# A change to a kernel

A Trainium2 kernel in raw Bass. Each change is traced through the code before it is run; then its result is given, and at the end why.

## The inputs

From the reference program:

~~~python
kernel_name = 'mk_decoder_preln_d1_seqx_r8_6ef2df'
~~~

The reference program's inputs, by name, type and shape:

~~~text
x: float32 [8, 256, 128]
ctx_1024: float32 [8, 1601, 128]
mask_Bx1x1xS2_ff0: float32 [8, 1, 1, 1601]
L0_attn_Wq: float32 [128, 128]
L0_attn_Wk: float32 [128, 128]
L0_attn_Wv: float32 [128, 128]
L0_attn_Wo: float32 [128, 128]
L0_attn_rel_emb: float32 [32, 16]
L0_xattn_cq_w: float32 [128, 128]
L0_xattn_cq_b: float32 [128]
L0_xattn_ck_w: float32 [128, 128]
L0_xattn_ck_b: float32 [128]
L0_xattn_cv_w: float32 [128, 128]
L0_xattn_cv_b: float32 [128]
L0_xattn_co_w: float32 [128, 128]
L0_xattn_co_b: float32 [128]
L0_xattn_co_g: float32 [128]
L0_xattn_co_be: float32 [128]
L0_xattn_sq_w: float32 [128, 128]
L0_xattn_sq_b: float32 [128]
L0_xattn_sk_w: float32 [128, 128]
L0_xattn_sk_b: float32 [128]
L0_xattn_sv_w: float32 [128, 128]
L0_xattn_sv_b: float32 [128]
L0_xattn_so_w: float32 [128, 128]
L0_xattn_so_b: float32 [128]
L0_xattn_so_g: float32 [128]
L0_xattn_so_be: float32 [128]
L0_xattn_fi_w: float32 [128, 512]
L0_xattn_fi_b: float32 [512]
L0_xattn_fo_w: float32 [512, 128]
L0_xattn_fo_b: float32 [128]
L0_xattn_fo_g: float32 [128]
L0_xattn_fo_be: float32 [128]
L0_ffn_w_gate: float32 [128, 8]
L0_ffn_w_gate_up: float32 [8, 128, 1024]
L0_ffn_w_down: float32 [8, 512, 128]
~~~

## The kernel

This version passes the check below. Parts that the changes do not touch are left out, as marked.

~~~python
import numpy as np
import concourse.bass as bass
from concourse import mybir
from contextlib import ExitStack
F32 = mybir.dt.float32
F32R = mybir.dt.float32r
BF16 = mybir.dt.bfloat16
U32 = mybir.dt.uint32
I32 = mybir.dt.int32
ALU = mybir.AluOpType
ACT = mybir.ActivationFunctionType
AX = mybir.AxisListType
B, S, D = 8, 256, 128
H, HD = 16, 8
NCTX = 1601
TOK = B * S
NT = TOK // 128
QT = S // 128
PAIRS = H // 2
HALF, ROW_TERMS, ROW_MASK = 64, 3, 51
SELF_ROWS, CROSS_ROWS = 51, 54
SLOT_Q, SLOT_K = (2, 1, 0), (1, 2, 0)
# ... lines 23 to 37 left out
LAST_BATCH = B - 1
# ... lines 39 to 44 left out
def head_selector():
    sel = np.zeros((128, 2, 2, 32), np.float32)
    for c in range(4):
        for parity in range(2):
            row = 2 * HD * parity + HD * (c % 2)
# ... lines 50 to 53 left out
class Build:
    def __init__(self, nc, ins, out):
        self.nc, self.ins, self.out = nc, ins, out
        self.stack = ExitStack()
        self.names = 0
        self.sems = []
    def sb(self, name, shape, dt=F32, stack=None):
        self.names += 1
        return (stack or self.stack).enter_context(self.nc.sbuf_tensor(f"{name}_{self.names}", shape, dt))
    def sem(self, name, stack):
        self.names += 1
        if not self.sems:
            stack.callback(self.clear)
        self.sems.append(self.nc.alloc_semaphore(f"{name}_{self.names}"))
        return self.sems[-1]
# ... lines 69 to 81 left out
    k.CAT = k.sb("CAT", [128, TOK])
# ... lines 83 to 97 left out
    k.HALF = k.sb("HALF", [128, NT])
# ... lines 99 to 120 left out
def split_parts(eng, ns, sem, base, parts, x):
    ns.tensor_copy(parts[0], x).then_inc(sem, 1)
    eng.wait_ge(sem, base + 1)
    split_lower(eng, ns, sem, base + 1, parts, x)
def split_lower(eng, ns, sem, base, parts, x):
    ns.tensor_tensor(x, x, parts[0], ALU.subtract).then_inc(sem, 1)
    eng.wait_ge(sem, base + 1)
    ns.tensor_copy(parts[1], x).then_inc(sem, 1)
    eng.wait_ge(sem, base + 2)
    ns.tensor_tensor(parts[2], x, parts[1], ALU.subtract).then_inc(sem, 1)
def load_queries(k, sp, n, c, sem, pairs=slice(0, PAIRS)):
    load_terms(k, sp, k.dQ[n], k.QP, RUNS_Q, c, sem, pairs)
def load_keys(k, sp, n, c, sem, pairs=slice(0, PAIRS)):
    load_terms(k, sp, k.dK[n], k.KP, RUNS_K, c, sem, pairs)
def load_terms(k, sp, dram, rows, runs, c, sem, pairs):
    tokens = slice(512 * c, 512 * (c + 1))
    for s in range(2):
        r = HALF * s + ROW_TERMS
        for first, places in runs:
            sp.dma_start(rows[r:r + HD * places, pairs, tokens],
                         dram.ap()[s, HD * first:HD * (first + places), pairs, tokens]).then_inc(sem, 16)
            r += HD * places
def store_terms(sp, dram, parts, c, sem):
    for s in range(2):
        sp.dma_start(dram.ap()[s].rearrange("(a d) p n -> (d p) a n", a=3)[:, :, 512 * c:512 * (c + 1)],
                     parts[HALF * s:HALF * (s + 1), :, 512 * c:512 * (c + 1)]).then_inc(sem, 16)
# ... lines 147 to 152 stand in the diff
            for j in range(4):
                last = k.nc.tensor.matmul(bank[32 * j:32 * j + 32, S * kind:S * (kind + 1)], k.SEL[:, kind, parity, :],
                                          slot_of(PAIRS * b + 2 * j + parity), start=(parity == 0), stop=(parity == 1),
                                          skip_group_check=True)
    return last
def join_and_measure(k, v, g, out, projected, other, sems):
    added, stats, meanvar, eps_added = sems
    nc, four = k.nc, slice(4 * g, 4 * g + 4)
    nc.vector.tensor_tensor(out[:, four, :], projected.rearrange("p (t d) -> p t d", t=4), other[:, four, :],
                            ALU.add).then_inc(added, 1)
# ... lines 163 to 169 left out
    nc.vector.tensor_scalar(k.RSTD[:, four], k.MV[:, four, 1], EPS, None, ALU.add).then_inc(eps_added, 1)
def root(k, pl, g, eps_added, rstd):
    four = slice(4 * g, 4 * g + 4)
    pl.wait_ge(eps_added, g + 1)
    k.nc.gpsimd.tensor_tensor(k.RSTD[:, four], k.RSTD[:, four], k.HALF[:, four], ALU.pow).then_inc(rstd, 1)
class Front:
# ... lines 176 to 179 left out
    def __init__(self, k, st):
        self.k = k
        late = k.LATE
        self.RAW = late[:, 0:512].rearrange("p (w n) -> p w n", w=4)
        self.QKW = late[:, 512:1024].rearrange("p (w n) -> p w n", w=4)
        self.HOT = late[0:NBUCKET, 1024:1024 + NREL]
        self.F = late[0:H, 1536:1536 + NREL]
        self.ANTI = late[:, 2048:2176]
        self.MASK = late[:, 2176:2176 + MASK_COLS + MASK_REST]
        self.EMB = late[0:NBUCKET, 2288:2288 + H]
        self.XF = k.CAT[:, :].rearrange("p (i n) -> p i n", i=4)
        self.BROW = k.sb("brow", [1, 8, D], stack=st)
        self.PROW = k.sb("prow", [1, 8, D], stack=st)
        self.REST = k.sb("rest", [H, NREL], stack=st)
        self.FPARTS = k.sb("fparts", [H, 3, NREL], BF16, stack=st)
        self.MPARTS = k.sb("mparts", [128, 3, MASK_COLS + MASK_REST], BF16, stack=st)
        self.PARTS = k.sb("parts", [128, 2, 3, TOK], BF16, stack=st)
        def sem(n):
            return k.sem(n, st)
        self.x_in = [sem(f"x_in{g}") for g in range(4)]
        self.weights_in, self.table_in, self.anti_in, self.late_in = (sem(n) for n in
                                                                      ("weights_in", "table_in", "anti_in", "late_in"))
        self.last_in = sem("last_in")
        self.rows_set, self.mask_cleared, self.weights_turned = sem("rows_set"), sem("mask_cleared"), sem("weights_turned")
        self.wqk_set, self.wvo_set, self.table, self.table_taken = (sem(n) for n in
                                                                    ("wqk_set", "wvo_set", "table", "table_taken"))
        self.stats, self.meanvar, self.eps_added, self.rstd = (sem(n) for n in ("stats", "meanvar", "eps_added", "rstd"))
        self.normed, self.turned, self.taken = sem("normed"), sem("turned"), sem("taken")
        self.projected, self.copied = sem("projected"), sem("copied")
        self.split = [sem("split_v"), sem("split_pool")]
        self.ones_set, self.v_ready, self.v_taken = sem("ones_set"), sem("v_ready"), sem("v_taken")
        self.half_set, self.cast, self.rows_ordered = sem("half_set"), sem("cast"), sem("rows_ordered")
        self.flip_set = sem("flip_set")
        self.cols_made, self.cols_taken = sem("cols_made"), sem("cols_taken")
        self.table_split, self.mask_split, self.weights_ordered = sem("table_split"), sem("mask_split"), sem("weights_ordered")
        self.tables_stored, self.mask_stored, self.mask_placed = sem("tables_stored"), sem("mask_stored"), sem("mask_placed")
        self.stored = [sem(f"stored{c}") for c in range(4)]
        self.first_in, self.rest_in = sem("first_in"), sem("rest_in")
        self.bias_in = [sem(f"bias_in{i}") for i in range(len(self.GROUPS))]
# ... lines 219 to 264 left out
    def scalar(self, act):
        k, nc, I = self.k, self.k.nc, self.k.ins
# ... lines 267 to 279 left out
        def take_projected(i):
            what, c = self.ITEMS[i]
            act.wait_ge(self.projected, i + 1)
            if i >= 4:
                act.wait_ge(self.split[0], 3 * self.TURN[i - 4])
# ... lines 285 to 316 left out
    def vector(self, v):
        k, nc = self.k, self.k.nc
        nc.vector.memset(self.MASK[:, MASK_COLS:], 0.0).then_inc(self.mask_cleared, 1)
        def measure(g):
# ... lines 321 to 327 left out
            nc.vector.tensor_scalar(k.RSTD[:, 4 * g:4 * g + 4], k.MV[:, 4 * g:4 * g + 4, 1], EPS, None,
                                    ALU.add).then_inc(self.eps_added, 1)
        def normalise(g):
            v.wait_ge(self.rstd, g + 1)
            for t in range(4 * g, 4 * g + 4):
                nc.vector.tensor_scalar(k.Y[:, t, :], k.X[:, t, :], k.MV[:, t, 0:1], k.RSTD[:, t:t + 1],
                                        ALU.subtract, ALU.mult).then_inc(self.normed, 1)
# ... lines 335 to 359 left out
    def split_item(self, eng, ns, i):
        what, c = self.ITEMS[i]
        eng.wait_ge(self.copied, i + 1)
# ... lines 363 to 365 left out
    def gpsimd(self, pl):
        k, nc = self.k, self.k.nc
        def find_root(g):
            four = slice(4 * g, 4 * g + 4)
            pl.wait_ge(self.eps_added, g + 1)
            nc.gpsimd.tensor_tensor(k.RSTD[:, four], k.RSTD[:, four], k.HALF[:, four], ALU.pow).then_inc(self.rstd, 1)
        nc.gpsimd.memset(k.HALF[:, :], -0.5).then_inc(self.half_set, 1)
# ... lines 373 to 375 left out
        pl.wait_ge(self.split[0], 6)
# ... lines 377 to 386 left out
    def wait_for_tables(self, eng, p):
        for n, pairs in enumerate(self.GROUPS):
            if p in pairs:
                eng.wait_ge(self.bias_in[n], 64)
    def scratch_free(self, eng):
        eng.wait_ge(self.weights_ordered, 1)
        eng.wait_ge(self.mask_split, 4)
        eng.wait_ge(self.tables_stored, 32)
    def store_item(self, eng, i):
        what, c = self.ITEMS[i]
        eng.wait_ge(self.split[self.OWNER[i]], 3 * self.TURN[i])
        store_terms(eng, (self.k.dQ if what == "q" else self.k.dK)[0], self.PARTS[:, int(what == "k"), :, :], c,
                    self.stored[c])
    def sync(self, sp, qk_in):
        k, I = self.k, self.k.ins
# ... lines 402 to 405 left out
        for s in range(2):
            sp.dma_start(k.QP[HALF * s:HALF * s + 3, :, :].bitcast(F32), zeros(k, [3, PAIRS])).then_inc(self.rows_set, 16)
            sp.dma_start(k.KP[HALF * s:HALF * s + 3, :, :].bitcast(F32),
                         zeros(k, [3, PAIRS], ones=True)).then_inc(self.rows_set, 16)
# ... lines 410 to 438 left out
        early, late = slice(0, PAIRS // 2), slice(PAIRS // 2, PAIRS)
# ... lines 440 to 462 left out
        sp.wait_ge(self.mask_stored, 32)
        for b in range(B):
# ... lines 465 to 470 stand in the diff
    ITEMS = [(what, c) for c in range(4) for what in "qk"]
    OWNER = [int(c > 0) for what, c in ITEMS]
    TURN = [1, 2] + list(range(1, 7))
    def __init__(self, k, st):
        self.k = k
        self.HS = k.sb("HS", [128, NT, D], stack=st)
        self.XF = k.sb("xf", [128, 8, 512], stack=st)
        self.PARTS = k.sb("parts", [128, 2, 3, TOK], BF16, stack=st)
        def sem(n):
            return k.sem(n, st)
        self.projected, self.added, self.stats, self.meanvar = (sem(n) for n in ("projected", "added", "stats", "meanvar"))
        self.eps_added, self.rstd, self.scaled, self.done = (sem(n) for n in ("eps_added", "rstd", "scaled", "done"))
        self.turned, self.taken, self.made, self.copied = (sem(n) for n in ("turned", "taken", "made", "copied"))
        self.split = [sem("split_v"), sem("split_pool")]
        self.ones_set, self.v_ready, self.v_taken = sem("ones_set"), sem("v_ready"), sem("v_taken")
        self.rows_set = sem("rows_set")
        self.stored = [sem(f"stored{c}") for c in range(4)]
        self.first_in, self.rest_in = sem("first_in"), sem("rest_in")
    def tensor(self, pe):
# ... lines 490 to 500 left out
            nc.tensor.matmul(k.RING[4 + i % 4], k.WQK[:, WQ["S"] + (what == "k"), :], k.XT[:, 512 * c:512 * (c + 1)],
                             start=True, stop=True).then_inc(self.made, 1)
        output(0)
        output(1)
        for g in range(4):
            pe.wait_ge(self.done, g + 1)
# ... lines 507 to 540 left out
    def vector(self, v):
        k, nc, HS = self.k, self.k.nc, self.HS
        def join(g):
            v.wait_ge(self.projected, g + 1)
            join_and_measure(k, v, g, HS, k.RING[g % 2], k.Y, (self.added, self.stats, self.meanvar, self.eps_added))
        def normalise(g):
            for t in range(4 * g, 4 * g + 4):
                nc.vector.scalar_tensor_tensor(out=HS[:, t, :], in0=HS[:, t, :], scalar=k.MV[:, t, 0:1],
                                               in1=k.ROWS[:, ROW["co_g"], :], op0=ALU.subtract,
                                               op1=ALU.mult).then_inc(self.scaled, 1)
# ... lines 551 to 555 left out
            last.then_inc(self.done, 1)
# ... lines 557 to 574 left out
    def split_item(self, eng, ns, i):
        what, c = self.ITEMS[i]
        eng.wait_ge(self.copied, i + 1)
# ... lines 578 to 580 left out
    def gpsimd(self, pl):
        k, nc = self.k, self.k.nc
        nc.gpsimd.memset(k.VPS[:, :, :, HD:HD + 1], 1.0).then_inc(self.ones_set, 1)
        for g in range(4):
            root(k, pl, g, self.eps_added, self.rstd)
        pl.wait_ge(self.done, 4)
        for i in range(2, 8):
            self.split_item(pl, nc.gpsimd, i)
    def prepare(self, i):
        k = self.k
        x, row, four = (k.Y, "so_b", slice(4 * i, 4 * i + 4)) if i < 4 else (k.X, "fo_be", slice(4 * i - 16, 4 * i - 12))
        k.nc.gpsimd.tensor_tensor(x[:, four, :], x[:, four, :],
                                  k.ROWS[:, ROW[row]:ROW[row] + 1, :].broadcast_to([128, 4, D]), ALU.add)
    def store_item(self, sp, i):
        what, c = self.ITEMS[i]
        sp.wait_ge(self.split[self.OWNER[i]], 3 * self.TURN[i])
        store_terms(sp, (self.k.dQ if what == "q" else self.k.dK)[2], self.PARTS[:, int(what == "k"), :, :], c,
                    self.stored[c])
    def sync(self, sp, qk_in):
        k = self.k
        for s in range(2):
            sp.dma_start(k.QP[HALF * s:HALF * s + 3, :, :].bitcast(F32), zeros(k, [3, PAIRS])).then_inc(self.rows_set, 16)
# ... lines 603 to 605 left out
        for pairs, done in ((slice(0, PAIRS // 2), self.first_in), (slice(PAIRS // 2, PAIRS), self.rest_in)):
            load_keys(k, sp, 2, 0, done, pairs)
            load_queries(k, sp, 2, 0, done, pairs)
        for c in range(1, 4):
            self.store_item(sp, 2 * c)
            self.store_item(sp, 2 * c + 1)
# ... lines 612 to 617 stand in the diff
    UNITS, PER_BATCH = B * PAIRS // 2, PAIRS // 2
    GRAIN, PM, SCORE = [k.BANK[0], k.BANK[1], k.PX], k.BANK[2], k.BANK[3:6]
    QK_LOADS = 16 * 2 * (len(RUNS_Q) + len(RUNS_K))
    NO = 5
# ... lines 622 to 635 stand in the diff
    run(pe_plan, {"g": lambda u, i: turns.append(("g", 4 * u + i)), "c": lambda b, i: turns.append(("c", b))})
    turn = {x: n for n, x in enumerate(turns)}
    def grain_bank(what, n):
        return GRAIN[turn[what, n] % 3]
    with ExitStack() as st:
        xt = k.XT[:, :].rearrange("p (r n) -> p r n", r=4)
        if bias:
            y = k.Y[:, :, :].rearrange("p (r t) d -> p r (t d)", r=4)
            more = [k.LATE[:, 2 * S * i:2 * S * (i + 1)] for i in range(NO - 1)]
# ... lines 645 to 648 left out
        own = k.sb("OT", [128, 2 * S], stack=st)
        PT = [xt[:, i, :] for i in range(4)] + [y[:, i, :] for i in range(4)]
        OT = more + [own[:, :]]
        MG = k.sb("MG", [128, 3, 2, 2, QT], stack=st)
        MN = k.sb("MN", [128, 3, 2, 2, QT], stack=st)
        MP = k.sb("MP", [128, 3, 8, 3], BF16, stack=st)
# ... lines 655 to 658 left out
        def sem(n):
            return k.sem(n, st)
        grain_made, grain_read, neg_ready, max_split = (sem(n) for n in
                                                        ("grain_made", "grain_read", "neg_ready", "max_split"))
        m_turned, m_rows, s_ready, exp_done = sem("m_turned"), sem("m_rows"), sem("s_ready"), sem("exp_done")
        m_rows_second = sem("m_rows_second")
        pv_done, o_read, sums_turned = sem("pv_done"), sem("o_read"), sem("sums_turned")
        rec_done, sums_done = sem("rec_done"), sem("sums_done")
# ... lines 667 to 672 stand in the diff
        def copy_maxima(copy, eng, u, heads, done):
            b, p = batch_of(2 * u)
            eng.wait_ge(m_turned, u + 1)
            for s in heads:
                rows = slice(HALF * s, HALF * s + 3)
                last = copy(k.QP[rows, p:p + 2, b * S:(b + 1) * S],
                            PM[:, :].bitcast(BF16)[rows, 0:2 * S].rearrange("r (j n) -> r j n", j=2))
            last.then_inc(done, 1)
        @block.tensor
        def _(pe):
# ... lines 683 to 692 stand in the diff
            def wait_for_grain(u, i):
                b, p = batch_of(2 * u + i // 2)
                bank = take_bank("g", 4 * u + i)
                if n_first(u, i):
                    pe.wait_ge(front.first_in if u == 0 else front.rest_in, QK_LOADS)
# ... lines 698 to 700 left out
            def n_first(u, i):
                return i == 0 and u in (0, PER_BATCH // 2)
# ... lines 703 to 714 left out
            def scores(u, i):
                n, s = 4 * u + i, i % 2
                b, p = batch_of(2 * u + i // 2)
                if bias and b == 0 and s == 0:
                    front.wait_for_tables(pe, p)
# ... lines 720 to 728 left out
                ahead = wait_for_grain(u + 2, i) if u + 2 < UNITS else None
# ... lines 730 to 742 left out
            def values(u, i):
# ... lines 744 to 746 left out
                else:
                    pe.wait_ge(o_read, u)
# ... lines 749 to 772 left out
            def batch_sums(b, i):
                pe.wait_ge(o_read, PER_BATCH * (b + 1))
                head_sums(k, take_bank("c", b), ot, b).then_inc(sums_turned, 1)
# ... lines 776 to 778 left out
        def _(act):
# ... lines 780 to 784 left out
                nc.scalar.activation(PT[n % 8], SCORE[n % 3][:, :], ACT.Exp).then_inc(exp_done, 1)
            def read_sums(u, i):
                act.wait_ge(pv_done, u + 1)
# ... lines 788 to 794 stand in the diff
            run(act_plan, {"s": exponentials, "o": read_sums,
                           "m": lambda u, i: copy_maxima(nc.scalar.copy, act, u, heads, m_rows)})
        @block.vector
        def _(v):
            front.vector(v)
            nc.vector.memset(k.PO[:, :], 0.0).then_inc(psum_cleared, 1)
            def maxima(u, i):
                n, j, s = 4 * u + i, i // 2, 1 - i % 2
                p = (2 * u + j) % PAIRS
                if bias and u < PER_BATCH and i % 2 == 0:
                    front.wait_for_tables(v, p)
# ... lines 806 to 810 left out
                if bias and n >= 2:
                    v.wait_ge(grain_read, n - 1)
                v.wait_ge(grain_made, n + 1)
                bank = grain_bank("g", n)
                if bias:
                    nc.vector.memset(TOUCH[0:1, n % 2:n % 2 + 1], 0.0)
                    for q in range(QT):
                        last = nc.vector.tensor_tensor_reduce(
                            out=JUNK[:, 2 * (n % 2) + q, :], in0=bank[:, S * q:S * (q + 1)],
                            in1=k.UQ[:, 2 * p + s, 128 * q:128 * q + S][:, ::-1], scale=1.0, scalar=-3.0e38,
                            op0=ALU.add, op1=ALU.max, accum_out=MG[:, u % 3, j, s, q:q + 1])
                    last.then_inc(grain_read, 1)
                else:
                    nc.vector.tensor_reduce(MN[:, u % 3, j, s, :], bank[:, :].rearrange("p (q n) -> p q n", q=QT),
                                            AX.X, ALU.max, negate=True).then_inc(grain_read, 1)
            def negate(u, i):
                v.wait_ge(grain_read, 4 * u + 4)
                if u >= 3:
                    v.wait_ge(max_split, 4 * (u - 2))
                nc.vector.tensor_scalar(MN[:, u % 3, :, :, :], MG[:, u % 3, :, :, :], -1.0, None,
# ... lines 831 to 844 stand in the diff
                actions["m"] = lambda u, i: copy_maxima(nc.vector.tensor_copy, v, u, (1,), m_rows_second)
            run(dve_plan, actions)
        @block.gpsimd
        def _(pl):
            front.gpsimd(pl)
            nc.gpsimd.memset(ZERO[:, :], 0.0).then_inc(zero_made, 1)
            pl.wait_ge(zero_made, 1)
            def copy(out, x):
                return nc.gpsimd.tensor_tensor(out, x, ZERO[:, :].broadcast_to(list(x.shape)), ALU.add)
            def split_maxima(u, i):
                if bias:
                    pl.wait_ge(neg_ready, u + 1)
                else:
                    pl.wait_ge(grain_read, 4 * u + 4)
# ... lines 859 to 861 left out
                parts = [MP[:, u % 3, :, a] for a in range(3)]
                copy(parts[0], x).then_inc(max_split, 1)
                pl.wait_ge(max_split, 4 * u + 1)
                nc.gpsimd.tensor_tensor(x, x, parts[0], ALU.subtract).then_inc(max_split, 1)
                pl.wait_ge(max_split, 4 * u + 2)
                copy(parts[1], x).then_inc(max_split, 1)
                pl.wait_ge(max_split, 4 * u + 3)
# ... lines 869 to 878 stand in the diff
    what, i = ("T", "T", "K", "K", "V", "V", None, None)[p], 2 * (p % 2)
    rounds = [(what, i, 0), (what, i + 1, 0)] if what else []
    bursts = {tiles[-1]: i for i, tiles in enumerate(V_BURSTS)}
    plan = []
    for j in range(T):
        t = j + LEAD
        plan.append(("s", t % T, t // T))
        if t % T == T - 2:
            plan.append(("h", T - 1, t // T))
        if j in (5, 10) and rounds:
# ... lines 889 to 900 stand in the diff
    for what, i, _ in cross_plan(PAIRS - 1):
        if what == "s":
            half = 1 - i % 2 if i < NTILES - 1 else 0
        if what == "g":
            order.append((rest[half] or rest[1 - half]).pop(0))
            half = 1 - half
    return order
def cross_steps(actions):
    for step in range(-2, B * PAIRS + 1):
        b, p = divmod(step, PAIRS)
        for what, i, ahead in cross_plan(p):
            if what not in actions:
                continue
            if what in ("T", "K", "V"):
# ... lines 915 to 921 stand in the diff
def cross_ring():
    turns = [(what, 0, i) for what in "TKV" for i in range(4)]
    cross_steps({what: lambda unit, i, what=what: turns.append((what, unit, i)) for what in "smcTKV"})
    return turns
def phase_cross(k):
    nc = k.nc
    T, N, G = NTILES, NCTX, 16
# ... lines 929 to 934 left out
    NP, NO = 8, 10
    GRAIN, RING = k.BANK[0:4], [k.BANK[4], k.BANK[5], k.PX]
    NG = len(GRAIN)
    TURNS = cross_ring()
# ... lines 939 to 944 left out
    with ExitStack() as st:
# ... lines 946 to 949 left out
        KF = xt[:, 0:2, :]
        OT = k.sb("OT", [128, NO, S], stack=st)
        MG = k.sb("MG", [128, 4, 4, 4], stack=st)
        MN = k.sb("MN", [128, 4, 4], stack=st)
        MP = k.sb("MP", [128, 4, 4, 3], BF16, stack=st)
# ... lines 955 to 958 left out
        KPARTS = k.sb("KPARTS", [128, 3, N], BF16, stack=st)
# ... lines 960 to 962 left out
        def sem(n):
            return k.sem(n, st)
# ... lines 965 to 967 left out
        o_read, sums_turned, rec_done, sums_done = sem("o_read"), sem("sums_turned"), sem("rec_done"), sem("sums_done")
# ... lines 969 to 975 left out
        rows_set, late_in, first_half = sem("rows_set"), sem("late_in"), sem("first_half")
        k_rest, projected, added, stats, meanvar = (sem(n) for n in ("k_rest", "projected", "added", "stats", "meanvar"))
# ... lines 978 to 983 stand in the diff
            def take_bank(what, unit, i):
                n = turn[what, unit, i]
                if n >= 3:
                    old, a, j = TURNS[n - 3]
                    if old == "s":
# ... lines 989 to 996 stand in the diff
                        pe.wait_ge(k_taken, 4 * a + j + 1)
                    else:
                        pe.wait_ge(v_taken, 4 * a + j + 1)
                return RING[n % 3]
            def grain(g, u):
                n = G * g + u
                b, p = batch_of(g)
                s, qt, _, a, w = grains[u]
                half = slice(HALF * s, HALF * s + CROSS_ROWS)
# ... lines 1006 to 1014 left out
                nc.tensor.matmul(GRAIN[n % NG][:, 0:w], k.QP[half, p, b * S + 128 * qt:b * S + 128 * (qt + 1)],
                                 k.KP[half, p, a:a + w], start=True, stop=True).then_inc(m_ready, 1)
# ... lines 1017 to 1027 left out
            def tile_product(g, t, s, bank, at):
                b, p = batch_of(g)
                half = slice(HALF * s, HALF * s + CROSS_ROWS)
# ... lines 1031 to 1034 left out
            def values(g, i):
                b, p = batch_of(g)
                pe.wait_ge(exp_done, T * g + V_BURSTS[i][-1] + 1)
                if i == 0:
                    if g > 0:
                        pe.wait_ge(o_read, g)
# ... lines 1041 to 1061 left out
            def batch_sums(b, i):
                pe.wait_ge(o_read, PAIRS * (b + 1))
                head_sums(k, take_bank("c", b, i), lambda g: OT[:, g % NO, :], b).then_inc(sums_turned, 1)
# ... lines 1065 to 1128 left out
        def _(act):
            def exponentials(g, t):
                n = T * g + t
                act.wait_ge(s_ready, n + 1)
                if n >= NP:
                    old, tile = divmod(n - NP, T)
                    act.wait_ge(pv_done, NV * old + burst_of[tile] + 1)
                nc.scalar.activation(PT[n % NP][0:rows[t], :], bank_of("s", g, t)[0:rows[t], :],
                                     ACT.Exp).then_inc(exp_done, 1)
            def place_maxima(g, i):
                b, p = batch_of(g)
                act.wait_ge(m_turned, g + 1)
                for s in range(2):
                    half_m = slice(HALF * s, HALF * s + 3)
                    last = nc.scalar.copy(k.QP[half_m, p, b * S:(b + 1) * S],
                                          bank_of("m", g, i)[:, :].bitcast(BF16)[half_m, 0:S])
                last.then_inc(m_rows, 1)
# ... lines 1146 to 1152 stand in the diff
                w = min(512, N - 512 * i)
                nc.scalar.copy(CT[:, 512 * i:512 * i + w], bank_of("T", b, i)[:, 0:w]).then_inc(ctx_t_taken, 1)
            def take_keys(b, i):
# ... lines 1156 to 1159 left out
                nc.scalar.activation(KF[:, i % 2, 0:w], bank_of("K", b, i)[:, 0:w], ACT.Identity,
# ... lines 1161 to 1197 left out
        def _(v):
            nc.vector.memset(k.PO[:, :], 0.0).then_inc(psum_cleared, 1)
            def maxima(g, u):
# ... lines 1201 to 1207 left out
            def negate(g, i):
                v.wait_ge(m_read, G * (g + 1))
                if g >= 4:
                    v.wait_ge(max_split, 4 * (g - 3))
                nc.vector.tensor_reduce(MN[:, g % 4, :], MG[:, g % 4, :, :], AX.X, ALU.max,
# ... lines 1213 to 1221 stand in the diff
                bank = bank_of("V", b, i)
                v.wait_ge(v_made, 4 * b + i + 1)
                if i == 0 and b >= 2:
                    v.wait_ge(pv_done, NV * PAIRS * (b - 1))
                for j, t in enumerate(fours[i]):
                    m = rows[t]
                    last = nc.vector.tensor_tensor(VP[b % 2][0:m, t, :, 0:HD],
                                                   bank[0:m, 128 * j:128 * (j + 1)].rearrange("p (h d) -> p h d", h=H),
                                                   k.ROWS[0:m, ROW["cv_b"], :].rearrange("p (h d) -> p h d", h=H),
                                                   ALU.add)
# ... lines 1232 to 1235 left out
            def normalise(g):
                v.wait_ge(rstd, g + 1)
                for t in range(4 * g, 4 * g + 4):
                    nc.vector.tensor_scalar(k.Y[:, t, :], k.X[:, t, :], k.MV[:, t, 0:1], k.RSTD[:, t:t + 1],
                                            ALU.subtract, ALU.mult).then_inc(normed, 1)
# ... lines 1241 to 1258 left out
            split_queries(1)
            normalise(3)
            v.wait_ge(vp_set, 2)
# ... lines 1262 to 1268 stand in the diff
            pl.wait_ge(zero_made, 1)
            def copy(out, x):
                return nc.gpsimd.tensor_tensor(out, x, ZERO[:, :].broadcast_to(list(x.shape)), ALU.add)
            def split_maxima(g, i):
# ... lines 1273 to 1275 left out
                x, parts = MN[:, g % 4, :], [MP[:, g % 4, :, a] for a in range(3)]
                copy(parts[0], x).then_inc(max_split, 1)
                pl.wait_ge(max_split, 4 * g + 1)
                nc.gpsimd.tensor_tensor(x, x, parts[0], ALU.subtract).then_inc(max_split, 1)
                pl.wait_ge(max_split, 4 * g + 2)
                copy(parts[1], x).then_inc(max_split, 1)
                pl.wait_ge(max_split, 4 * g + 3)
                nc.gpsimd.tensor_tensor(parts[2], x, parts[1], ALU.subtract).then_inc(max_split, 1)
            def split_keys(b, i):
# ... lines 1285 to 1288 left out
                done = 4 * (4 * (b - 1) + i)
                x, parts = KF[:, i % 2, 0:w], [KPARTS[:, j, a:a + w] for j in SLOT_K]
                copy(parts[0], x).then_inc(k_split, 1)
                pl.wait_ge(k_split, done + 1)
                nc.gpsimd.tensor_tensor(x, x, parts[0], ALU.subtract).then_inc(k_split, 1)
                pl.wait_ge(k_split, done + 2)
                copy(parts[1], x).then_inc(k_split, 1)
                pl.wait_ge(k_split, done + 3)
                nc.gpsimd.tensor_tensor(parts[2], x, parts[1], ALU.subtract).then_inc(k_split, 1)
# ... lines 1298 to 1310 left out
            nc.gpsimd.memset(VP[1][:, :, :, :], 1.0).then_inc(vp_set, 1)
            split_first_keys(2)
            root(k, pl, 3, eps_added, rstd)
# ... lines 1314 to 1320 stand in the diff
                four = slice(4 * g, 4 * g + 4)
                nc.gpsimd.tensor_tensor(k.Y[:, four, :], k.Y[:, four, :],
                                        k.ROWS[:, ROW["co_b"]:ROW["co_b"] + 1, :].broadcast_to([128, 4, D]), ALU.add)
        @block.sync
        def _(sp):
# ... lines 1326 to 1333 left out
            def store_parts(b):
# ... lines 1335 to 1339 left out
                for s in range(2):
                    half = slice(HALF * s, HALF * (s + 1))
                    sp.dma_start(dC[b, s, HD:4 * HD, :, :].rearrange("(a d) p n -> (d p) a n", a=3),
                                 KPARTS[half, :, :]).then_inc(k_stored, 16)
                    sp.dma_start(dC[b, s, 0:HD, :, :].rearrange("d p n -> (d p) n"),
                                 KPARTS[half, SLOT_K[0], :]).then_inc(k_stored, 16)
                sp.wait_ge(k_stored, 64 * (b + 1))
            def load_keys(b, p):
                for s in range(2):
                    r = HALF * s + ROW_TERMS
                    sp.dma_start(k.KP[r:r + 4 * HD, p, 0:N], dC[b, s, 0:4 * HD, p, :]).then_inc(kp_in[p], 16)
                    sp.dma_start(k.KP[r + 4 * HD:r + 6 * HD + 3, p, 0:N],
                                 dC[b, s, 2 * HD:4 * HD + 3, p, :]).then_inc(kp_in[p], 16)
# ... lines 1353 to 1355 left out
            for s in range(2):
                m, mask = HALF * s, HALF * s + ROW_MASK
                sp.dma_start(k.QP[m:m + 3, :, :].bitcast(F32), zeros(k, [3, PAIRS])).then_inc(rows_set, 16)
                sp.dma_start(k.QP[mask:mask + 3, :, :].bitcast(F32), zeros(k, [3, PAIRS], ones=True)).then_inc(rows_set, 16)
# ... lines 1360 to 1373 left out
            for c in range(2, 4):
                sp.wait_ge(q_split[1], 3 * (c - 1))
# ... lines 1376 to 1392 stand in the diff
        GE = k.sb("GE", [128, 2, FT, 512], stack=st)
        HS = k.sb("HS", [128, NT, D], stack=st)
        RES = k.sb("RES", [128, NT, D], stack=st)
        def sem(n):
            return k.sem(n, st)
# ... lines 1398 to 1523 left out
        def _(v):
            def measure(n, g, x):
# ... lines 1526 to 1532 left out
                nc.vector.tensor_scalar(k.RSTD[:, four], k.MV[:, four, 1], EPS, None, ALU.add).then_inc(eps_added, 1)
            def join(i, n, g, residual):
                four = slice(4 * g, 4 * g + 4)
                v.wait_ge(projected, i + 1)
                nc.vector.tensor_tensor(HS[:, four, :], JOIN[g % 2].rearrange("p (t d) -> p t d", t=4),
                                        residual[:, four, :], ALU.add).then_inc(added, 1)
                v.wait_ge(added, i + 1)
                measure(n, g, HS)
            def normalise(i, n, g, gain, out, shift, done):
                for t in range(4 * g, 4 * g + 4):
                    nc.vector.scalar_tensor_tensor(out=HS[:, t, :], in0=HS[:, t, :], scalar=k.MV[:, t, 0:1],
                                                   in1=k.ROWS[:, ROW[gain], :], op0=ALU.subtract,
                                                   op1=ALU.mult).then_inc(scaled, 1)
# ... lines 1546 to 1600 left out
    raw, sem = k.RAW[:, e % RAWS, :], k.w_in[e % RAWS]
# ... lines 1602 to 1620 left out
def phase_experts(k):
    nc = k.nc
    with ExitStack() as st:
        WG, WUP, WDP, IOTA = k.WG, k.WUP, k.WDP, k.IOTA
        NS, NC = SLOT_TILES, 2 * NT
# ... lines 1626 to 1660 left out
        VALUES = spare[:, NC * NS:3 * NC * NS].rearrange("p (c v s) -> p c v s", c=NC, v=2)
# ... lines 1662 to 1679 left out
        step, exp_done, consts = (k.sem(n, st) for n in ("gate_step", "exp_done", "consts"))
# ... lines 1681 to 1776 left out
        def _(act):
# ... lines 1778 to 1782 left out
            for c in range(2):
                half = slice(NT * c, NT * (c + 1))
# ... lines 1785 to 2001 left out
def kernel(**inputs):
# ... lines 2003 to 2009 left out
    for name, a in data.items():
        arrays[f"in_{name}"] = a
        ins[name] = nc.dram_tensor(f"in_{name}", a.shape, _mybir.dt.from_np(a.dtype), kind="ExternalInput").ap()
# ... lines 2013 to 2016 left out
~~~

## The check

Each version is built for the chip and then run in the instruction-level simulator with its race detector on. The run must end, and the outputs must be finite and agree with the reference within bounds. A version can fail by a data race, a semaphore race, a deadlock, NaN or inf, wrong values, a read of memory that it has not written, or a refusal by the build. The simulator fills memory that was never written with NaN and refuses most reads of bytes that still belong to an earlier tile. The race detector takes semaphore waits and drains, with what follows from them, as order. Queue order serves between TensorE's matmuls and transposes, except in the row-tile case below; on another engine it does not order a compute instruction's write after an earlier compute instruction's read, whatever the distance. It also counts as data races, when nothing orders them, two engines on one PSUM bank and 32-partition quadrant, reads included; two matmuls from different row tiles of one tiling mode into one bank and quadrant; and two Pool instructions in which different Q7 cores both read or both write the same 16 partitions, the cores being counted from each operand's start partition. A wait on an engine's compute instruction covers its earlier compute instructions. Most reads of SBUF or PSUM bytes last written under another tensor's name are refused, padding included.

## Change 1, to the kernel above

~~~diff
--- before.py
+++ after.py
@@ -147,6 +147,53 @@
 NTILES = CTX_TILES
 def batch_of(g):
     return divmod(g, PAIRS)
+class Shares:
+    CHUNK = S // 8
+    def __init__(self, k, st):
+        self.k = k
+        self.VALUES = k.sb("VALUES", [128, 2, S], stack=st)
+        self.TOTALS = k.sb("TOTALS", [128, 2, self.CHUNK], stack=st)
+        self.SHARE = k.sb("SHARE", [128, self.CHUNK], stack=st)
+        self.SPREAD = k.sb("SPREAD", [128, S], stack=st)
+        self.moved = [k.sem(f"moved{i}", st) for i in range(2)]
+        self.totalled, self.joined, self.inverted, self.spread, self.divided = (
+            k.sem(n, st) for n in ("totalled", "joined", "inverted", "spread", "divided"))
+    def move(self, sp, b, p, out):
+        k, done = self.k, self.moved[b % 2]
+        for half in range(2):
+            for s in range(2):
+                row = HALF * half + 32 * s
+                sp.dma_start(self.VALUES[16 * p + HD * s:16 * p + HD * (s + 1), half, :],
+                             out[row:row + HD, :]).then_inc(done, 16)
+            sp.dma_start(self.TOTALS[16 * p:16 * (p + 1), half, :],
+                         out[HALF * half + HD:HALF * (half + 1):32, :]).then_inc(done, 16)
+    def wait_moved(self, eng, b):
+        eng.wait_ge(self.moved[b % 2], 16 * 6 * PAIRS * (b // 2 + 1))
+    def join(self, pl, b):
+        k = self.k
+        self.wait_moved(pl, b)
+        if b > 0:
+            pl.wait_ge(self.inverted, b)
+        k.nc.gpsimd.tensor_tensor(self.TOTALS[:, 0, :], self.TOTALS[:, 0, :], self.TOTALS[:, 1, :],
+                                  ALU.add).then_inc(self.totalled, 1)
+        k.nc.gpsimd.tensor_tensor(k.CAT[:, b * S:(b + 1) * S], self.VALUES[:, 0, :], self.VALUES[:, 1, :],
+                                  ALU.add).then_inc(self.joined, 1)
+    def invert(self, v, b):
+        v.wait_ge(self.totalled, b + 1)
+        if b > 0:
+            v.wait_ge(self.spread, 128 * b)
+        self.k.nc.vector.reciprocal(self.SHARE[:, :], self.TOTALS[:, 0, :]).then_inc(self.inverted, 1)
+    def lay(self, sp, b):
+        sp.wait_ge(self.inverted, b + 1)
+        if b > 0:
+            sp.wait_ge(self.divided, b)
+        for d in range(HD):
+            sp.dma_start(self.SPREAD[d:128:HD, :], self.SHARE[:, :]).then_inc(self.spread, 16)
+    def divide(self, pl, b):
+        k, here = self.k, slice(b * S, (b + 1) * S)
+        pl.wait_ge(self.spread, 128 * (b + 1))
+        pl.wait_ge(self.joined, b + 1)
+        k.nc.gpsimd.tensor_tensor(k.CAT[:, here], k.CAT[:, here], self.SPREAD[:, :], ALU.mult).then_inc(self.divided, 1)
 def head_sums(k, bank, slot_of, b):
     for kind in range(2):
         for parity in range(2):
@@ -465,6 +512,7 @@
             for s in range(2):
                 src = bass.AP(tensor=flat.tensor, offset=b * NCTX, ap=[[B * NCTX, 3], [0, PAIRS], [1, NCTX]])
                 sp.dma_start(k.dC.ap()[b, s, 4 * HD:, :, :], src).then_inc(self.mask_placed, 16)
+    def settle(self, sp):
         sp.wait_ge(self.mask_placed, 16 * 2 * B)
         sp.wait_ge(self.last_in, 32)
 class Middle:
@@ -612,6 +660,8 @@
             sp.wait_ge(self.stored[c], 64)
             load_keys(k, sp, 2, c, qk_in[c])
             load_queries(k, sp, 2, c, qk_in[c])
+    def settle(self, sp):
+        pass
 def phase_self(k, name):
     nc = k.nc
     bias = name == "A"
@@ -622,14 +672,18 @@
     pe_plan = [("g", 0, 3), ("s", 0, 1), ("g", 1, 3), ("s", 1, 1), ("g", 2, 3), ("s", 2, 1), ("g", 3, 3), ("s", 3, 1),
                ("m", 0, 2), ("c", 0, 0), ("v", 0, 0)]
     act_plan = [("s", 0, 1), ("o", 0, -1), ("s", 1, 1), ("s", 2, 1), ("m", 0, 2), ("s", 3, 1)]
-    dve_plan = [("g", 0, 3), ("g", 1, 3), ("g", 2, 3), ("m", 0, 2), ("g", 3, 3), ("neg", 0, 3), ("c", 0, 0)]
-    pool_plan = [("split", 0, 3)]
+    dve_plan = [("g", 0, 3), ("g", 1, 3), ("inv", 2, 0), ("g", 2, 3), ("m", 0, 2), ("g", 3, 3), ("neg", 0, 3), ("c", 0, 0)]
+    pool_plan = [("split", 0, 3), ("join", 1, 0), ("div", 3, 0)]
     def run(plan, actions):
         for step in range(-3, UNITS + 1):
             for what, i, ahead in plan:
                 if what == "c":
-                    if step > 0 and step % PER_BATCH == 0 and what in actions:
-                        actions[what](step // PER_BATCH - 1, i)
+                    if step == UNITS and what in actions:
+                        actions[what](LAST_BATCH, i)
+                elif what in ("join", "inv", "div"):
+                    b, late = divmod(step - i, PER_BATCH)
+                    if what in actions and late == 0 and 1 <= b <= LAST_BATCH:
+                        actions[what](b - 1, i)
                 elif what in actions and 0 <= step + ahead < UNITS:
                     actions[what](step + ahead, i)
     turns = []
@@ -667,6 +721,7 @@
         qk_in = [sem(f"qk_in{c}") for c in range(4)]
         psum_cleared, zero_made = sem("psum_cleared"), sem("zero_made")
         front = (Front if bias else Middle)(k, st)
+        shares = Shares(k, st)
         block = st.enter_context(nc.Block())
         def ot(g):
             return OT[(g // 2) % NO][:, S * (g % 2):S * (g % 2 + 1)]
@@ -683,10 +738,7 @@
             def take_bank(what, n):
                 if turn[what, n] >= 3:
                     old, m = turns[turn[what, n] - 3]
-                    if old == "g":
-                        pe.wait_ge(grain_read, m + 1)
-                    else:
-                        pe.wait_ge(sums_done, m + 1)
+                    pe.wait_ge(grain_read, m + 1)
                 return grain_bank(what, n)
             def half(s):
                 return slice(HALF * s, HALF * s + SELF_ROWS)
@@ -788,7 +840,7 @@
                 if bias and u == 0:
                     front.scratch_free(act)
                 if u >= NO:
-                    act.wait_ge(sums_turned, (u - NO) // PER_BATCH + 1)
+                    shares.wait_moved(act, (u - NO) // PER_BATCH)
                 nc.scalar.copy(OT[u % NO], k.PO[:, :]).then_inc(o_read, 1)
             heads = (0, 1) if bias else (0,)
             front.scalar(act)
@@ -831,14 +883,12 @@
                                         ALU.mult).then_inc(neg_ready, 1)
             def divide(b, i):
                 bank = grain_bank("c", b)
-                v.wait_ge(sums_turned, b + 1)
-                if b > 0:
-                    v.wait_ge(sums_done, b)
+                v.wait_ge(sums_turned, 1)
                 nc.vector.reciprocal(REC, bank[:, S:2 * S]).then_inc(rec_done, 1)
-                v.wait_ge(rec_done, b + 1)
+                v.wait_ge(rec_done, 1)
                 nc.vector.tensor_tensor(k.CAT[:, b * S:(b + 1) * S], bank[:, 0:S], REC,
                                         ALU.mult).then_inc(sums_done, 1)
-            actions = {"g": maxima, "c": divide}
+            actions = {"g": maxima, "c": divide, "inv": lambda b, i: shares.invert(v, b)}
             if bias:
                 actions["neg"] = negate
             else:
@@ -869,10 +919,22 @@
                 nc.gpsimd.tensor_tensor(parts[2], x, parts[1], ALU.subtract).then_inc(max_split, 1)
                 if not bias and UNITS // 2 <= u < UNITS // 2 + 8:
                     front.prepare(u - UNITS // 2)
-            run(pool_plan, {"split": split_maxima})
+            run(pool_plan, {"split": split_maxima, "join": lambda b, i: shares.join(pl, b),
+                            "div": lambda b, i: shares.divide(pl, b)})
         @block.sync
         def _(sp):
             front.sync(sp, qk_in)
+            for u in range(UNITS - PER_BATCH):
+                b, first = batch_of(2 * u)
+                if first == 0 and b > 0:
+                    sp.wait_ge(shares.joined, b)
+                sp.wait_ge(o_read, u + 1)
+                for j in range(2):
+                    shares.move(sp, b, first + j, ot(2 * u + j))
+                if u % PER_BATCH == 1 and b > 0:
+                    shares.lay(sp, b - 1)
+            shares.lay(sp, LAST_BATCH - 1)
+            front.settle(sp)
 V_BURSTS = (range(0, 4), range(4, 8), range(8, NTILES))
 def cross_plan(p):
     T, G, LEAD = NTILES, 16, 3
@@ -889,12 +951,14 @@
             plan.append(rounds[j // 10])
         if j == 1 and p == 0:
             plan.append(("c", 0, 0))
+        if j == 3 and p == 2:
+            plan.append(("inv", 0, 0))
         if j in bursts:
             if bursts[j] == 1:
                 plan.append(("m", 0, 1))
             plan.append(("v", bursts[j], 0))
         plan += [("g", g, 2) for g in range(G * (j + 1) // T if j else 0, min(G, G * (j + 2) // T))]
-    return plan + [("o", 0, 0), ("neg", 0, 2), ("split", 0, 2)]
+    return plan + [("o", 0, 0), ("neg", 0, 2), ("split", 0, 2)] + {1: [("join", 0, 0)], 3: [("div", 0, 0)]}.get(p, [])
 def grain_order(chunks):
     rest = [[(s, qt, u, a, w) for qt in range(QT) for u, (a, w) in enumerate(chunks)] for s in range(2)]
     order, half = [], 0
@@ -915,7 +979,10 @@
                 if 0 <= b < LAST_BATCH:
                     actions[what](b + 1, i)
             elif what == "c":
-                if b > 0:
+                if b == B:
+                    actions[what](b - 1, i)
+            elif what in ("join", "inv", "div"):
+                if 0 < b < B:
                     actions[what](b - 1, i)
             elif 0 <= step + ahead < B * PAIRS:
                 actions[what](step + ahead, i)
@@ -978,6 +1045,7 @@
         eps_added, rstd, normed, y_turned, x_taken = (sem(n) for n in
                                                       ("eps_added", "rstd", "normed", "y_turned", "x_taken"))
         kp_in = [sem(f"kp_in{p}") for p in range(PAIRS)]
+        shares = Shares(k, st)
         block = st.enter_context(nc.Block())
         @block.tensor
         def _(pe):
@@ -989,8 +1057,6 @@
                         pe.wait_ge(exp_done, T * a + j + 1)
                     elif old == "m":
                         pe.wait_ge(m_rows, a + 1)
-                    elif old == "c":
-                        pe.wait_ge(sums_done, a + 1)
                     elif old == "T":
                         pe.wait_ge(ctx_t_taken, 4 * a + j + 1)
                     elif old == "K":
@@ -1146,7 +1212,7 @@
             def read_sums(g, i):
                 act.wait_ge(pv_done, NV * (g + 1))
                 if g >= NO:
-                    act.wait_ge(sums_turned, (g - NO) // PAIRS + 1)
+                    shares.wait_moved(act, (g - NO) // PAIRS)
                 nc.scalar.copy(OT[:, g % NO, :], k.PO[:, 0:S]).then_inc(o_read, 1)
             def take_turned(b, i):
                 act.wait_ge(ctx_turned, 4 * b + i + 1)
@@ -1213,9 +1279,9 @@
                                         negate=True).then_inc(neg_ready, 1)
             def divide(b, i):
                 bank = bank_of("c", b, i)
-                v.wait_ge(sums_turned, b + 1)
+                v.wait_ge(sums_turned, 1)
                 nc.vector.reciprocal(REC[:, :], bank[:, S:2 * S]).then_inc(rec_done, 1)
-                v.wait_ge(rec_done, b + 1)
+                v.wait_ge(rec_done, 1)
                 nc.vector.tensor_tensor(k.CAT[:, b * S:(b + 1) * S], bank[:, 0:S], REC[:, :],
                                         ALU.mult).then_inc(sums_done, 1)
             def take_values(b, i):
@@ -1262,7 +1328,8 @@
             v.wait_ge(late_in, 48)
             for i in range(4):
                 take_values(0, i)
-            cross_steps({"g": maxima, "neg": negate, "c": divide, "V": take_values})
+            cross_steps({"g": maxima, "neg": negate, "c": divide, "V": take_values,
+                         "inv": lambda b, i: shares.invert(v, b)})
         @block.gpsimd
         def _(pl):
             nc.gpsimd.memset(ZERO[:, :], 0.0).then_inc(zero_made, 1)
@@ -1314,7 +1381,8 @@
             split_first_keys(3)
             split_queries(2)
             split_queries(3)
-            cross_steps({"split": split_maxima, "K": split_keys})
+            cross_steps({"split": split_maxima, "K": split_keys, "join": lambda b, i: shares.join(pl, b),
+                         "div": lambda b, i: shares.divide(pl, b)})
             pl.wait_ge(late_in, 48)
             pl.wait_ge(y_turned, 4)
             for g in range(4):
@@ -1376,17 +1444,30 @@
                 store_queries(c)
             for p in range(3, PAIRS):
                 load_keys(0, p)
+            def move(b, p):
+                g = PAIRS * b + p
+                if p == 0 and b > 0:
+                    sp.wait_ge(shares.joined, b)
+                sp.wait_ge(o_read, g + 1)
+                shares.move(sp, b, p, OT[:, g % NO, :])
             for b in range(LAST_BATCH):
                 sp.wait_ge(ctx_turned, 4 * (b + 2))
                 if b + 2 < B:
                     load_context(b + 2)
+                for p in range(4):
+                    move(b, p)
+                    if p == 1 and b > 0:
+                        shares.lay(sp, b - 1)
                 store_parts(b + 1)
                 for p in range(PAIRS):
                     sp.wait_ge(s_ready, T * (PAIRS * b + p + 1))
                     load_keys(b + 1, p)
+                    if p >= 4:
+                        move(b, p)
                 if b % 2 == 0 and b + 2 < B:
                     sp.wait_ge(q_stored, 32 * 4)
                     load_queries(k, sp, 1, b // 2 + 1, qk_in[b // 2 + 1])
+            shares.lay(sp, LAST_BATCH - 1)
 def phase_tail(k):
     nc = k.nc
     with ExitStack() as st:
~~~

### Trace

1. Hunks in order.
 - `class Shares`: new SBUF tensors VALUES [128,2,256], TOTALS [128,2,32], SHARE [128,32], SPREAD [128,256]; semaphores moved0/1, totalled, joined, inverted, spread, divided; methods move, wait_moved, join, invert, lay, divide.
 - Front and Middle: the final waits become `settle`.
 - `phase_self` plans: "c" only at step UNITS; "join" 1, "inv" 2 and "div" 3 steps after a batch ends.
 - `take_bank` loses its `sums_done` branch; `read_sums` waits `wait_moved` instead of `sums_turned`; `divide` waits for 1.
 - Sync queue of `phase_self`: a loop of moves and lays.
 - `cross_plan`, `cross_steps`, `take_bank`, `read_sums`, `divide`, Pool and Sync queues of `phase_cross`: the same scheme.

2. Layout of `move`. With p=0, half=0, s=1, row = 32, and `out[32:40, :]` goes to VALUES partitions 8..15. The totals source `out[8:64:32, :]` takes partitions 8 and 40, 2×256 = 512 values; the destination is 16×32 = 512 values. In flat order, head s and token n land at partition 16p+8s+n//32, column n%32. `lay` sends SHARE (128×32) to `SPREAD[d:128:8, :]` (16×256), so partition 8h+d gets all 256 reciprocals of head h. VALUES has head 2p+s, dim d at 16p+8s+d, which agrees. Partitions step in dim 0 alone on each side. Whether the builder takes DMA sides of equal count and unequal shape is not shown by the printed lines.

3. Counts. One pair makes 2×(2+1) = 6 DMAs, 96 increments; a batch of 8 pairs makes 768 = `16 * 6 * PAIRS`. `lay` makes 8 DMAs, 128 = `128 * (b + 1)`. Could batch 2's increments on moved[0] meet batch 0's wait? Batch 2 waits `joined` 2, behind Pool's join of batch 1, which follows Pool's join of batch 0 and its wait for 768. The early wait is met only by batch 0's increments.

4. The last batch by the old path. "c" runs once, at step 32 in self and 64 in cross, so `sums_turned` and `rec_done` reach 1, matching the literals. After it no "g", "s" or "m" unit is below the bound, and T/K/V require b < LAST_BATCH, so no later turn follows a "c" in the ring. The removed `sums_done` waits guard nothing any more.

5. OT reuse in self. ACT at u=5 rewrites slot 0 (unit 0) after `wait_moved(act, 0)`, 768 on moved[0]: units 0..3 moved. At u=9 it waits for batch 1, which covers unit 4. At u=31, (31-5)//4 = 6: units 24..27 moved, and unit 26 sat in that slot. The wait covers each reuse.

6. Does this hang? For ACT u=9 (step 10) the sync queue must get through move 4, move 5, `lay(0)`, move 6, move 7. `lay(0)` needs `inverted` 1, DVE step 6, after maxima of unit 9 grains 0 and 1, made by PE step 6. Nothing there depends on ACT step 10. No cycle appears.

7. VALUES reuse. Batch 1's first move does `sp.wait_ge(shares.joined, b)` with b=1. `joined` is on Pool's second add, which reads VALUES, and a wait on it covers the earlier TOTALS add too. VALUES is closed.

8. TOTALS reuse. Readers in batch 0: Pool's add, then `reciprocal(self.SHARE[:, :], self.TOTALS[:, 0, :]).then_inc(self.inverted, 1)` on VectorE. What orders batch 1's DMA writes into `TOTALS[16p:16(p+1), half, :]` after that VectorE read? The sync queue at u=4 waits `joined` 1 and `o_read` 5. `joined` is incremented by Pool, whose join of batch 0 itself waits only `moved`, and the VectorE work that its earlier `split_maxima` calls wait for comes before the invert; `wait_ge(self.inverted, b)` applies for b > 0, and it sits in the join, not the move. So `joined` 1 says nothing of `inverted`.

9. Could `o_read` 5 imply it? That is ACT's read of unit 4, at ACT step 5. VectorE's invert of batch 0 sits at step 4+2 = 6, after the "g" of unit 9's grains 0 and 1. The unit 4 values need maxima of unit 4, which VectorE finished at step 1. So `o_read` 5 does not follow the invert.

10. Sync order: u=4 moves pairs 0 and 1, u=5 moves pairs 2 and 3, and only then `if u % PER_BATCH == 1 and b > 0: shares.lay(...)` waits `inverted`. Moves of pairs 4..7 are behind that wait; pairs 0..3, partitions 0..63 of TOTALS, are not. They write half 0, which the reciprocal reads. Nor is the reverse order given: invert waits `totalled` 1 only. The DMA write and the VectorE read are unordered, and the writes may well land first, putting batch 1's partial sums into batch 0's shares.

11. Cross repeats it: `move(1, 0)` waits `joined` 1 and `o_read` 9, while the invert is at step 10 (p=2, j=3), and `lay` comes after p=1. Pairs 0 and 1, partitions 0..31, are exposed.

12. Others, briefly. SHARE: invert b waits `spread` 128·b. SPREAD: `lay` waits `divided`. CAT: divide waits `joined` and `spread`. All Pool operands are SBUF and start at partition 0, so each core keeps to its own 16 partitions. The new tensors add under 4 KiB per partition; the total cannot be formed.

13. Weighing. The TOTALS write against the reciprocal's read has no ordering chain on any schedule, and is met in the first self phase at batch 1. Wrong values would be a consequence, but the race detector should report the access pair. The only rival is a build refusal over the unequal DMA shapes, which nothing printed supports. The forecast is a data race on TOTALS.

Verdict before the run: it fails with a data race (chance of passing: 5 in 100).

### Result

The version failed with a data race.

~~~text
RaceCondition: Single-core race (core 0)
WRITE(TOTALS_108) without proper synchronization with prior op READ(TOTALS_108) which is DVE instruction #281, but this WRITE is only synchronized with DVE instructions through #270. The current op is SDMA packets on HWDGE queue of SP (qSPDynamicHW) engines 0,1 (#174 on engine 0).
Prior Instruction I-3111 : DVE Reciprocal wait:S[totalled_113]>=1 out=[dt.float32@SHARE_109_set:[[32, 128], [1, 32]]] in=[dt.float32@TOTALS_108_set:[[64, 128], [1, 32]]]  update:S[inverted_115]++1
Current Instruction I-4247 :  SP DMACopy out=[dt.float32@TOTALS_108_set:[[64, 16], [1, 1], [1, 32]]] in=[dt.float32@OT_22_set+4096:[[16384, 2], [32, 8], [1, 32]]] queue=qSPDynamicHW mode=Copy oob_is_err=True cce_op=AluOpType.bypass single_packet=False ant_dge_precooked=False  update:S[moved1_112]+=16
~~~

## Trying a fix

Step 8 found this: I-4247, batch 1's first TOTALS write (`moved1`, from `OT_22_set`), is synchronized with DVE only through #270, while `Reciprocal` I-3111 is #281. Both callers of `move` need `inverted` beside `joined`; the phase_cross copy is step 11's.

~~~diff
--- before.py
+++ after.py
@@ -928,4 +928,5 @@
                 b, first = batch_of(2 * u)
                 if first == 0 and b > 0:
+                    sp.wait_ge(shares.inverted, b)
                     sp.wait_ge(shares.joined, b)
                 sp.wait_ge(o_read, u + 1)
@@ -1448,4 +1449,5 @@
                 g = PAIRS * b + p
                 if p == 0 and b > 0:
+                    sp.wait_ge(shares.inverted, b)
                     sp.wait_ge(shares.joined, b)
                 sp.wait_ge(o_read, g + 1)
~~~

With `inverted` at b, every earlier reciprocal has finished before the next batch writes TOTALS, in both phases. The wait adds no new kind of dependency: `lay(b - 1)` asks the same count two units (self) or two pairs (cross) later, and the invert needs only the previous batch's moves. ACT and Pool wait for whole batches, so no cycle should form. A second fault that the race hid, perhaps in left-out lines, is the remaining risk. Chance of passing: 82 in 100.

The patched version passed the check.

The run confirms the added order in the self phase; the phase_cross wait was not tested alone, and nothing was run on a chip. This cures the fault. It orders slightly more than needed: the VALUES copies of the batch's first two units (self) or two pairs (cross) wait for the reciprocal too, though it does not read VALUES. "the invert needs only the previous batch's moves" is false: it also waits `spread` for b > 0 and follows grains in VectorE's queue.

## Why change 1 failed

A refill must be ordered after every reader of its bytes, on whichever engine; the message applies this rule. Before the change, `take_bank` waited for `sums_done`, on VectorE's last read of the sums' bank, before reusing it. A chip would be exposed too: the Trainium skill's overview says engines run independently and unsynchronised access to one memory is a real hazard, so batch 1's sums could enter batch 0's shares (not run).

The trace in hindsight. Steps 8 to 10 decided it, and the message confirms them. One slip, without weight: step 1 says "Front and Middle: the final waits become `settle`", but Middle's `settle` is only `pass`; just Front's two waits moved. The counts of 6 DMAs and 96 per pair and 768 per batch hold, and step 12's "under 4 KiB" is 3456 bytes per partition.

The result settles step 2's doubt: the build took the totals DMA of 2 by 8 by 32 into 16 by 32. Step 11's like exposure in the cross phase was not run to a report; the patched version has the `inverted` wait there as well.

To carry over. When a DMA refills a buffer that two engines read in turn, check that the issuing queue waits for the last reader, directly or through a chain of waits; a semaphore that the first reader raises without waiting for the last one does not order the refill, nor does another engine's wait that the issuing queue does not follow.
